# A change to a kernel

A Trainium2 kernel in Tile for eight cores. Each change is traced through the code before it is run; then its result is given, and at the end why.

## The inputs

From the reference program:

~~~python
kernel_name = 'mk_seq_preln_d1_jaxref_r4_ae2892'
~~~

The reference program's inputs, by name, type and shape, before any split over the cores:

~~~text
L0_attn_x: bfloat16 [16, 1024, 256]
L0_attn_W_omega: bfloat16 [256, 256]
L0_attn_b_omega: bfloat16 [256]
L0_attn_log_scale: bfloat16 [256]
L0_attn_ln_gamma: bfloat16 [1024]
L0_attn_ln_beta: bfloat16 [1024]
L0_attn_W1: bfloat16 [512, 1024]
L0_attn_b1: bfloat16 [512]
L0_attn_W2: bfloat16 [256, 512]
L0_attn_b2: bfloat16 [256]
L0_ffn_W1: bfloat16 [1024, 256]
L0_ffn_b1: bfloat16 [1024]
L0_ffn_W2: bfloat16 [256, 1024]
L0_ffn_b2: bfloat16 [256]
~~~

## The kernel

This version passes the check below.

~~~python
import numpy as np
import ml_dtypes
import concourse.bass as bass
import concourse.tile as tile
from concourse import mybir
from concourse.libnrt import (
    PhysicalAddress,
    get_dma_mask_from_physical,
    logical_to_physical_core_id,
)
BF = mybir.dt.bfloat16
F32 = mybir.dt.float32
I32 = mybir.dt.int32
I16 = mybir.dt.int16
ACT = mybir.ActivationFunctionType
ALU = mybir.AluOpType
PSUM = bass.MemoryType.PSUM
S = 1024
D = 256
EPS = 1e-5
TURN = 65536.0
SIN_SCALE = float(np.float32(2 * np.pi / TURN * (1 - 4e-7)))
CORES = 8
GROUPS = [
    (0, 0, 256),
    (0, 256, 384),
    (0, 640, 384),
    (1, 0, 384),
    (1, 384, 384),
    (1, 768, 256),
]
def input_shard_spec():
    every = ("core_a", "core_b", "hbm")
    return {
        "L0_attn_x": (every, None, None),
        "L0_attn_W1": (("core_a", "core_b"), None),
        "L0_attn_b1": (("core_a", "core_b"),),
        "L0_attn_W2": (every, None),
    }
def kernel(tc, ins, outs):
    nc = tc.nc
    out = outs[0]
    x = ins["L0_attn_x"]
    v, s, g, pe = nc.vector, nc.scalar, nc.gpsimd, nc.tensor
    pos = np.arange(1, S + 1, dtype=np.float64)
    ps = 1.0 / np.sqrt(pos)
    rows_np = np.stack([np.sqrt((pos - 1) / pos), ps]).astype(np.float32)
    tok = np.stack(
        [np.sqrt(pos) / 1024, ps / 1024, ps * ps / 1024, np.sqrt(pos), ps, ps], axis=-1
    )
    tok_np = tok.reshape(8, 128, 6).transpose(1, 0, 2).astype(np.float32).copy()
    rows_d = nc.inline_tensor(rows_np, name="rows_c")
    tok_d = nc.inline_tensor(tok_np, name="tok_c")
    id_d = nc.inline_tensor(np.eye(128, dtype=ml_dtypes.bfloat16), name="ident_c")
    from contextlib import ExitStack
    with ExitStack() as st:
        cp = st.enter_context(tc.tile_pool(name="consts", bufs=1))
        wn = st.enter_context(tc.tile_pool(name="wnat", bufs=1))
        sp = st.enter_context(tc.tile_pool(name="work", bufs=2))
        sm = st.enter_context(tc.tile_pool(name="small", bufs=3))
        po = st.enter_context(tc.tile_pool(name="outp", bufs=1))
        pmm = st.enter_context(tc.tile_pool(name="pmm", bufs=3, space=PSUM))
        ptr = st.enter_context(tc.tile_pool(name="ptr", bufs=1, space=PSUM))
        ptk = st.enter_context(tc.tile_pool(name="ptk", bufs=2, space=PSUM))
        pom = st.enter_context(tc.tile_pool(name="pom", bufs=2, space=PSUM))
        xt = {}
        def load_x(gi, eng):
            b, t0, n = GROUPS[gi]
            k = n // 128
            t = cp.tile([128, k, D], BF, name=f"x{gi}")
            eng.dma_start(
                out=t[:], in_=x[b, t0 : t0 + n, :].rearrange("(i p) d -> p i d", p=128)
            )
            xt[gi] = t
        pid = nc.sync.partition_id()
        load_x(0, nc.sync)
        wo_n = wn.tile([128, 2, 256], BF, name="wo_n")
        s.dma_start(
            out=wo_n[:], in_=ins["L0_attn_W_omega"].rearrange("(h p) d -> p h d", p=128)
        )
        def colvec(name, k, eng):
            t = wn.tile([128, k], BF, name=f"cv_{name}")
            eng.dma_start(out=t[:], in_=ins[name].rearrange("(k p) -> p k", p=128))
            return t
        ls_c = colvec("L0_attn_log_scale", 2, s)
        bo_c = colvec("L0_attn_b_omega", 2, s)
        ident = cp.tile([128, 128], BF, name="ident")
        nc.sync.dma_start(out=ident[:], in_=id_d[:, :])
        half = pid % 2
        w1_n = wn.tile([128, 2, 512], BF, name="w1_n")
        ga_r = wn.tile([128, 2, 512], BF, name="ga_r")
        be_r = wn.tile([128, 2, 512], BF, name="be_r")
        for q in range(2):
            ks = bass.ds((half if q == 0 else 1 - half) * 512, 512)
            nc.sync.dma_start(out=w1_n[:, q, :], in_=ins["L0_attn_W1"][:, ks])
            for t, nm in ((ga_r, "L0_attn_ln_gamma"), (be_r, "L0_attn_ln_beta")):
                nc.sync.dma_start(out=t[:, q, :], in_=ins[nm][ks].partition_broadcast(128))
        tokc = cp.tile([128, 8, 6], F32, name="tokc")
        nc.sync.dma_start(out=tokc[:], in_=tok_d[:, :, :])
        ratio = cp.tile([128, S], F32, name="ratio")
        btab = cp.tile([128, 2, S], F32, name="btab")
        nc.sync.dma_start(
            out=btab[:, 1, :256], in_=rows_d[1:2, :256].partition_broadcast(128)
        )
        f1_n = wn.tile([128, 2048], BF, name="f1_n")
        nc.sync.dma_start(
            out=f1_n[:].rearrange("p (m k) -> p m k", m=8),
            in_=ins["L0_ffn_W1"].rearrange("(p m) k -> p m k", p=128),
        )
        f2_n = wn.tile([128, 2048], BF, name="f2_n")
        nc.sync.dma_start(
            out=f2_n[:].rearrange("p (m k) -> p m k", m=2),
            in_=ins["L0_ffn_W2"].rearrange("(p m) k -> p m k", p=128),
        )
        b1_c = wn.tile([128, 1], BF, name="b1_c")
        s.dma_start(out=b1_c[:], in_=ins["L0_attn_b1"].rearrange("(p o) -> p o", o=1))
        w2_n = wn.tile([32, 512], BF, name="w2_n")
        s.dma_start(out=w2_n[:], in_=ins["L0_attn_W2"][:, :])
        f_n = wn.tile([128, 2, 256], BF, name="f_n")
        nc.sync.dma_start(
            out=f_n[:, 0, :], in_=ins["L0_ffn_W1"][bass.ds(pid * 128, 128), :]
        )
        nc.sync.dma_start(
            out=f_n[:, 1, :].rearrange("p (h k) -> p h k", h=2),
            in_=ins["L0_ffn_W2"].rearrange("(h p) k -> p h k", p=128)[
                :, :, bass.ds(pid * 128, 128)
            ],
        )
        nc.sync.dma_start(out=ratio[:, :256], in_=rows_d[0:1, :256].partition_broadcast(128))
        load_x(1, nc.sync)
        b2r = cp.tile([128, 256], BF, name="b2r")
        s.dma_start(out=b2r[:], in_=ins["L0_attn_b2"][:].partition_broadcast(128))
        nc.sync.dma_start(
            out=btab[:, 1, 256:], in_=rows_d[1:2, 256:].partition_broadcast(128)
        )
        nc.sync.dma_start(out=ratio[:, 256:], in_=rows_d[0:1, 256:].partition_broadcast(128))
        fb1_r = wn.tile([8, 128], BF, name="fb1_r")
        nc.sync.dma_start(out=fb1_r[:], in_=ins["L0_ffn_b1"].rearrange("(k p) -> k p", p=128))
        fb2r = cp.tile([128, 256], BF, name="fb2r")
        nc.sync.dma_start(out=fb2r[:], in_=ins["L0_ffn_b2"][:].partition_broadcast(128))
        for gi in range(2, len(GROUPS)):
            load_x(gi, nc.sync)
        ones_b = cp.tile([128, 1], BF, name="ones_b")
        v.memset(ones_b[:], 1.0)
        ones_f = cp.tile([128, 128], F32, name="ones_f")
        v.memset(ones_f[:], 1.0)
        halfpi = cp.tile([128, 1], F32, name="halfpi")
        v.memset(halfpi[:], float(np.pi / 2))
        mhalf = cp.tile([128, 8], F32, name="mhalf")
        v.memset(mhalf[:], -0.5)
        w = {}
        els = cp.tile([128, 2], F32, name="els")
        bvec = cp.tile([128, 2], F32, name="bvec")
        w1x = wn.tile([128, 1152], BF, name="w1x")
        g.memset(w1x[:, 1024:], 0.0)
        FW, F1O, F2O, W2O = 1280, 640, 896, 1152
        pay = cp.tile([128, FW], BF, name="pay")
        wcat = cp.tile([128, CORES, FW], BF, name="wcat")
        def transpose_blocks(dst_evac, blocks, width):
            t = pmm.tile([128, 1024], BF, name="tr", tag="mm")
            for off, n, src in blocks:
                pe.transpose(t[:, off : off + n], src, ident[:n, :n])
            dst_evac(t[:, :width])
        def prep_vec():
            s.activation(els[:], ls_c[:], ACT.Exp)
            v.tensor_scalar(
                out=els[:], in0=els[:], scalar1=float(TURN / (2 * np.pi)), scalar2=None,
                op0=ALU.mult,
            )
            v.tensor_tensor(out=bvec[:], in0=els[:], in1=bo_c[:], op=ALU.mult)
        def prep_btab(a, b):
            for h in range(2):
                g.tensor_scalar(
                    out=btab[:, h, a:b], in0=btab[:, 1, a:b], scalar1=bvec[:, h : h + 1],
                    scalar2=0.0, op0=ALU.mult, op1=ALU.add,
                )
        def prep_wo():
            wo_s = wn.tile([128, 2, 256], BF, name="wo_s")
            for h in range(2):
                v.tensor_scalar(
                    out=wo_s[:, h, :], in0=wo_n[:, h, :], scalar1=els[:, h : h + 1],
                    scalar2=None, op0=ALU.mult,
                )
            woT = cp.tile([128, 2, 256], BF, name="woT")
            transpose_blocks(
                lambda p: s.copy(out=woT[:].rearrange("p a b -> p (a b)"), in_=p),
                [
                    (kd * 256 + e * 128, 128, wo_s[:, e, kd * 128 : (kd + 1) * 128])
                    for kd in range(2)
                    for e in range(2)
                ],
                512,
            )
            w["woT"] = woT
        def prep_w1():
            sums = wn.tile([128, 4], F32, name="sums")
            junk = wn.tile([128, 1024], BF, name="junk1")
            flat = lambda t: t[:].rearrange("p q k -> p (q k)")
            v.scalar_tensor_tensor(
                out=w1x[:, :1024], in0=flat(w1_n), scalar=1.0, in1=flat(ga_r),
                op0=ALU.mult, op1=ALU.mult, accum_out=sums[:, 0:1],
            )
            v.scalar_tensor_tensor(
                out=junk[:], in0=flat(w1_n), scalar=1.0, in1=flat(be_r),
                op0=ALU.mult, op1=ALU.mult, accum_out=sums[:, 1:2],
            )
            v.tensor_scalar(
                out=sums[:, 2:3], in0=sums[:, 0:1], scalar1=1.0 / 1024, scalar2=None, op0=ALU.mult
            )
            v.tensor_scalar(
                out=w1x[:, :512], in0=w1x[:, :512], scalar1=sums[:, 2:3], scalar2=None,
                op0=ALU.subtract,
            )
            v.tensor_tensor(out=sums[:, 3:4], in0=sums[:, 1:2], in1=b1_c[:], op=ALU.add)
            v.tensor_copy(out=w1x[:, 1024:1025], in_=sums[:, 3:4])
            v.tensor_tensor(
                out=w1x[:, 1025:1026], in0=sums[:, 3:4], in1=w1x[:, 1024:1025], op=ALU.subtract
            )
        def prep_w1_tr():
            transpose_blocks(
                lambda p: s.copy(out=pay[:, :F1O], in_=p),
                [
                    (j * 128, 128, w1x[:, k * 128 : (k + 1) * 128])
                    for j, k in enumerate((0, 1, 2, 3, 8))
                ],
                F1O,
            )
        asum = wn.tile([128, 2], F32, name="asum")
        fq = wn.tile([128, 2, 256], BF, name="fq")
        def prep_abs1():
            ajunk = wn.tile([128, 2048], BF, name="ajunk")
            s.activation(ajunk[:], f1_n[:], ACT.Abs, accum_out=asum[:, 0:1])
        def prep_abs2():
            v.tensor_reduce(
                out=asum[:, 1:2], in_=f2_n[:], axis=mybir.AxisListType.X, op=ALU.add,
                apply_absolute_value=True,
            )
        def prep_quant():
            aps = ptr.tile([128, 4], F32, name="aps", tag="tr")
            pe.matmul(aps[:, 0:2], ones_f[:], asum[:], start=True, stop=True)
            th = wn.tile([128, 4], F32, name="th")
            c = 0.5 / float(1024 * 256)
            for q, sg in enumerate((1.0, -1.0)):
                v.tensor_scalar(
                    out=th[:, 2 * q : 2 * q + 2], in0=aps[:, 0:2], scalar1=sg * c,
                    scalar2=sg * 0.5 * EPS, op0=ALU.mult, op1=ALU.add,
                )
            lo = wn.tile([128, 2, 256], BF, name="qlo")
            hi = wn.tile([128, 2, 256], BF, name="qhi")
            for q in range(2):
                v.tensor_scalar(
                    out=hi[:, q, :], in0=f_n[:, q, :], scalar1=th[:, q : q + 1], scalar2=None,
                    op0=ALU.is_gt,
                )
                v.tensor_scalar(
                    out=lo[:, q, :], in0=f_n[:, q, :], scalar1=th[:, 2 + q : 3 + q],
                    scalar2=None, op0=ALU.is_lt,
                )
            v.tensor_tensor(out=fq[:], in0=hi[:], in1=lo[:], op=ALU.subtract)
        def prep_f_tr():
            transpose_blocks(
                lambda p: s.copy(out=pay[:, F1O:], in_=p),
                [(q * 128, 128, fq[:, q // 2, (q % 2) * 128 :][:, :128]) for q in range(4)]
                + [(512 + k * 32, 32, w2_n[:, k * 128 : (k + 1) * 128]) for k in range(4)],
                FW - F1O,
            )
        def gather_weights():
            inc = cc.remote_dma_broadcast_einops(
                wcat[:], pay[:], remote_sem=cc.sems[NG], repeat="R p f -> S p R f"
            )
            cc.wait_inc(cc.sems[NG], inc, acquire=[wcat[:]])
        def prep_bias():
            cps = ptr.tile([128, 16], F32, name="cps", tag="tr")
            for m in range(4):
                pe.matmul(
                    cps[:, m : m + 1], wcat[:, 2 * m, 512:F1O], ones_b[:],
                    start=True, stop=True,
                )
            c1 = cp.tile([128, 4], F32, name="c1")
            v.tensor_copy(out=c1[:], in_=cps[:, :4])
            w["c1"] = c1
        def prep_fb1():
            t = pmm.tile([128, 1024], BF, name="tr", tag="mm")
            pe.transpose(t[:, :8], fb1_r[:], ident[:8, :8])
            fb1 = cp.tile([128, 8], F32, name="fb1")
            v.tensor_copy(out=fb1[:], in_=t[:, :8])
            w["fb1"] = fb1
        G = {gi: {} for gi in range(len(GROUPS))}
        NG = len(GROUPS)
        LAST = NG - 1
        def dims(gi):
            b, t0, N = GROUPS[gi]
            return t0, N, N // 128, t0 // 128
        def a_ln(gi):
            t0, N, k, i0 = dims(gi)
            xg = xt[gi]
            bst = sm.tile([128, 4, 6], F32, name="bst", tag="bst")
            mv = sm.tile([128, 4, 2], F32, name="mv", tag="mv")
            for i in range(k):
                v.bn_stats(out=bst[:, i, :], in_=xg[:, i, :])
            for i in range(k):
                v.bn_aggr(out=mv[:, i, :], in_=bst[:, i, :])
            sc = sm.tile([128, 8, 4], F32, name="sc", tag="sc")
            ve, rstd, rp, nmean, r1, nb2, v1, t1 = (sc[:, j, :k] for j in range(8))
            mean, var = mv[:, :k, 0], mv[:, :k, 1]
            g.tensor_scalar(out=ve, in0=var, scalar1=1.0, scalar2=EPS, op0=ALU.mult, op1=ALU.add)
            g.tensor_tensor(out=rstd, in0=ve, in1=mhalf[:, :k], op=ALU.pow)
            v.tensor_scalar(out=nmean, in0=mean, scalar1=-1.0, scalar2=None, op0=ALU.mult)
            G[gi].update(r1=r1, nb2=nb2, v1=v1, t1=t1, rstd=rstd, rp=rp, nmean=nmean, var=var)
        def a_xp(gi):
            t0, N, k, i0 = dims(gi)
            xg, q = xt[gi], G[gi]
            e = v if gi == 0 else g
            e.tensor_tensor(out=q["rp"], in0=q["rstd"], in1=tokc[:, i0 : i0 + k, 4], op=ALU.mult)
            xp = sp.tile([128, 4, D], BF, name="xp", tag="xp", bufs=2)
            for i in range(k):
                e.tensor_scalar(
                    out=xp[:, i, :], in0=xg[:, i, :], scalar1=q["nmean"][:, i : i + 1],
                    scalar2=q["rp"][:, i : i + 1], op0=ALU.add, op1=ALU.mult,
                )
            q["xp"] = xp
            r1, nb2, v1, t1, rstd, nmean, var = (
                q[n] for n in ("r1", "nb2", "v1", "t1", "rstd", "nmean", "var")
            )
            g.tensor_scalar(out=r1, in0=rstd, scalar1=1.0, scalar2=1.0, op0=ALU.mult, op1=ALU.add)
            g.tensor_tensor(out=nb2, in0=nmean, in1=rstd, op=ALU.mult)
            g.tensor_tensor(out=t1, in0=rstd, in1=rstd, op=ALU.mult)
            g.tensor_tensor(out=t1, in0=t1, in1=var, op=ALU.mult)
            g.tensor_scalar(out=v1, in0=t1, scalar1=0.25, scalar2=EPS, op0=ALU.mult, op1=ALU.add)
        def a_xres(gi):
            t0, N, k, i0 = dims(gi)
            xg, q = xt[gi], G[gi]
            xres = sp.tile([128, 4, D], BF, name="xres", tag="xres", bufs=3)
            for i in range(k):
                g.tensor_scalar(
                    out=xres[:, i, :], in0=xg[:, i, :], scalar1=q["r1"][:, i : i + 1],
                    scalar2=q["nb2"][:, i : i + 1], op0=ALU.mult, op1=ALU.add,
                )
                g.tensor_tensor(out=xres[:, i, :], in0=xres[:, i, :], in1=b2r[:], op=ALU.add)
            q["xres"] = xres
        def a_tr(gi):
            t0, N, k, i0 = dims(gi)
            xp = G[gi]["xp"]
            xpT = sp.tile([128, 2, 512], BF, name="xpT", tag="xpT")
            tp = ptr.tile([128, 2, 512], BF, name="tp", tag="tr")
            for i in range(k):
                for h in range(2):
                    pe.transpose(
                        tp[:, h, i * 128 : (i + 1) * 128], xp[:, i, h * 128 : (h + 1) * 128], ident[:]
                    )
            s.copy(out=xpT[:, :, :N], in_=tp[:, :, :N])
            G[gi]["xpT"] = xpT
        def a_om(gi, h):
            t0, N, k, i0 = dims(gi)
            xpT = G[gi]["xpT"]
            if h == 0:
                G[gi]["phi"] = sp.tile([128, 2, 512], I32, name="phi", tag="phi")
            phi = G[gi]["phi"]
            if True:
                om = pom.tile([128, 512], F32, name="om", tag="om")
                for kd in range(2):
                    pe.matmul(
                        om[:, :N], w["woT"][:, kd, h * 128 : (h + 1) * 128], xpT[:, kd, :N],
                        start=kd == 0, stop=kd == 1,
                    )
                init = 0.0
                if t0:
                    pN = GROUPS[gi - 1][2]
                    init = G[gi - 1]["phi"][:, h, pN - 1 : pN]
                v.tensor_tensor_scan(
                    phi[:, h, :N], btab[:, h, t0 : t0 + N], om[:, :N], init, ALU.add, ALU.add
                )
        def a_sin(gi):
            t0, N, k, i0 = dims(gi)
            phi = G[gi]["phi"]
            low = phi[:].bitcast(I16).rearrange("p h (n two) -> p h n two", two=2)[:, :, :N, 0]
            cs = sp.tile([128, 2, 2, 512], BF, name="cs", tag="cs")
            ab = sp.tile([128, 2, 512], F32, name="ab", tag="ab", bufs=1)
            s.activation(ab[:, :, :N], low, ACT.Abs)
            s.activation(cs[:, 0, :, :N], ab[:, :, :N], ACT.Sin, scale=-SIN_SCALE, bias=halfpi[:])
            s.activation(cs[:, 1, :, :N], low, ACT.Sin, scale=SIN_SCALE)
            G[gi]["cs"] = cs
        def a_cm(gi):
            t0, N, k, i0 = dims(gi)
            cs, xpT = G[gi]["cs"], G[gi]["xpT"]
            cm = sp.tile([128, 2, 2, 512], BF, name="cm", tag="cm")
            for j in range(2):
                v.tensor_tensor(
                    out=cm[:, j, :, :N], in0=cs[:, j, :, :N], in1=xpT[:, :, :N], op=ALU.mult
                )
            G[gi]["cm"] = cm
            G[gi]["Y"] = sp.tile([128, 2, 2, 512], BF, name="Y", tag="Y")
            G[gi]["Y2"] = sp.tile([128, 2, 2, 512], BF, name="Y2", tag="Y2", bufs=1)
        def a_y(gi, j):
            t0, N, k, i0 = dims(gi)
            cm, Y = G[gi]["cm"], G[gi]["Y"]
            for h in range(2):
                init = 0.0
                if t0:
                    pN = GROUPS[gi - 1][2]
                    init = G[gi - 1]["Y"][:, j, h, pN - 1 : pN]
                v.tensor_tensor_scan(
                    Y[:, j, h, :N], ratio[:, t0 : t0 + N], cm[:, j, h, :N], init, ALU.mult, ALU.add
                )
        def a_y2(gi, j):
            t0, N, k, i0 = dims(gi)
            s.activation(G[gi]["Y2"][:, j, :, :N], G[gi]["Y"][:, j, :, :N], ACT.Square)
        def a_ret(gi):
            t0, N, k, i0 = dims(gi)
            Y, cs = G[gi]["Y"], G[gi]["cs"]
            m1 = sp.tile([128, 2, 2, 512], BF, name="m1", tag="m1", bufs=1)
            m2 = sp.tile([128, 2, 2, 512], BF, name="m2", tag="m2", bufs=1)
            R = sp.tile([128, 2, 2, 512], BF, name="R", tag="R")
            f = lambda t: t.rearrange("p a b n -> p (a b) n")
            v.tensor_tensor(
                out=f(m1[:])[:, :, :N], in0=f(Y[:])[:, :, :N], in1=f(cs[:])[:, :, :N], op=ALU.mult
            )
            v.tensor_tensor(out=R[:, 0, :, :N], in0=m1[:, 0, :, :N], in1=m1[:, 1, :, :N], op=ALU.add)
            for j in range(2):
                v.tensor_tensor(
                    out=m2[:, j, :, :N], in0=Y[:, 1 - j, :, :N], in1=cs[:, j, :, :N], op=ALU.mult
                )
            v.tensor_tensor(out=R[:, 1, :, :N], in0=m2[:, 0, :, :N], in1=m2[:, 1, :, :N], op=ALU.subtract)
            G[gi]["R"] = R
        def a_stat(gi):
            t0, N, k, i0 = dims(gi)
            q = G[gi]
            cm, R, Y2 = q["cm"], q["R"], q["Y2"]
            ss = ptr.tile([128, 4, 4], F32, name="ss", tag="tr")
            for c, src in ((0, cm), (2, Y2), (1, R)):
                for i in range(k):
                    sl = slice(i * 128, (i + 1) * 128)
                    for u in range(4):
                        pe.matmul(
                            ss[:, i, c : c + 1], src[:, u // 2, u % 2, sl], ones_b[:],
                            start=u == 0, stop=u == 3,
                        )
            sb = sm.tile([128, 4, 8], F32, name="sb", tag="sb")
            v.tensor_tensor(out=sb[:, :k, 0:3], in0=ss[:, :k, 0:3], in1=tokc[:, i0 : i0 + k, 0:3], op=ALU.mult)
            v.tensor_tensor(out=sb[:, :k, 3], in0=sb[:, :k, 0], in1=sb[:, :k, 1], op=ALU.add)
            v.tensor_tensor(out=sb[:, :k, 5], in0=sb[:, :k, 2], in1=q["v1"], op=ALU.add)
            v.tensor_tensor(out=sb[:, :k, 4], in0=sb[:, :k, 3], in1=sb[:, :k, 3], op=ALU.mult)
            v.tensor_tensor(out=sb[:, :k, 5], in0=sb[:, :k, 5], in1=sb[:, :k, 4], op=ALU.subtract)
            g.tensor_tensor(out=sb[:, :k, 6], in0=sb[:, :k, 5], in1=mhalf[:, :k], op=ALU.pow)
            AB = sm.tile([128, 4, 2], BF, name="AB", tag="AB")
            for j in range(2):
                g.tensor_tensor(
                    out=AB[:, :k, j], in0=sb[:, :k, 6], in1=tokc[:, i0 : i0 + k, 3 + j], op=ALU.mult
                )
            q["AB"] = AB
        def a_rows(gi):
            t0, N, k, i0 = dims(gi)
            AB = G[gi]["AB"]
            rows = sp.tile([128, 2, 512], BF, name="rows", tag="rows", bufs=1)
            for j in range(2):
                rp_ = pmm.tile([128, 512], F32, name="rowp", tag="mm")
                for i in range(k):
                    pe.matmul(
                        rp_[:, i * 128 : (i + 1) * 128],
                        AB[:, i, j : j + 1].to_broadcast([128, 128]), ident[:],
                        start=True, stop=True,
                    )
                s.copy(out=rows[:, j, :N], in_=rp_[:, :N])
            G[gi]["rows"] = rows
        def a_cx(gi):
            t0, N, k, i0 = dims(gi)
            q = G[gi]
            rows = q["rows"]
            cx = sp.tile([128, 8, 512], BF, name="cx", tag="cx", bufs=2)
            for j, src in enumerate((q["cm"], q["R"])):
                v.tensor_tensor(
                    out=cx[:, 4 * j : 4 * j + 4, :N],
                    in0=src[:].rearrange("p a b n -> p (a b) n")[:, :, :N],
                    in1=rows[:, j : j + 1, :N].to_broadcast([128, 4, N]), op=ALU.mult,
                )
            q["cx"] = cx
        def m_w1(gi, m):
            t0, N, k, i0 = dims(gi)
            cx = G[gi]["cx"]
            if m == 0:
                G[gi]["h1"] = sp.tile([128, 4, 512], BF, name="h1", tag="h1", bufs=1)
            h1 = G[gi]["h1"]
            z = pmm.tile([128, 512], F32, name="z", tag="mm")
            for kk in range(8):
                pe.matmul(
                    z[:, :N], wcat[:, 2 * m + kk // 4, (kk % 4) * 128 :][:, :128], cx[:, kk, :N],
                    start=kk == 0, stop=kk == 7,
                )
            s.activation(h1[:, m, :N], z[:, :N], ACT.Gelu, bias=w["c1"][:, m : m + 1])
        def m_w2(gi):
            t0, N, k, i0 = dims(gi)
            q = G[gi]
            h1, xres = q["h1"], q["xres"]
            x1 = sp.tile([128, 4, D], BF, name="x1", tag="x1")
            bst = sm.tile([128, 4, 6], F32, name="bst2", tag="bst2")
            mv = sm.tile([128, 4, 2], F32, name="mv2", tag="mv2")
            for p in range((k + 1) // 2):
                e = min(2 * p + 2, k)
                z = ptk.tile([128, 2, 256], F32, name="zt", tag="tk")
                for i in range(2 * p, e):
                    u = i - 2 * p
                    for kk in range(4):
                        pe.matmul(
                            z[:, u, :], h1[:, kk, i * 128 : (i + 1) * 128], wcat[:, :, W2O + kk * 32 : W2O + (kk + 1) * 32],
                            start=kk == 0, stop=kk == 3,
                        )
                v.tensor_tensor(
                    out=x1[:, 2 * p : e, :], in0=z[:, : e - 2 * p, :], in1=xres[:, 2 * p : e, :],
                    op=ALU.add,
                )
            for i in range(k):
                v.bn_stats(out=bst[:, i, :], in_=x1[:, i, :])
            for i in range(k):
                v.bn_aggr(out=mv[:, i, :], in_=bst[:, i, :])
            sc = sm.tile([128, 3, 4], F32, name="sc2", tag="sc2")
            ve, rstd, nmean = (sc[:, j, :k] for j in range(3))
            g.tensor_scalar(out=ve, in0=mv[:, :k, 1], scalar1=1.0, scalar2=EPS, op0=ALU.mult, op1=ALU.add)
            g.tensor_tensor(out=rstd, in0=ve, in1=mhalf[:, :k], op=ALU.pow)
            v.tensor_scalar(out=nmean, in0=mv[:, :k, 0], scalar1=-1.0, scalar2=None, op0=ALU.mult)
            q.update(x1=x1, rstd2=rstd, nmean2=nmean)
        def m_xn(gi):
            t0, N, k, i0 = dims(gi)
            q = G[gi]
            xn = sp.tile([128, 4, D], BF, name="xn", tag="xn", bufs=1)
            for i in range(k):
                g.tensor_scalar(
                    out=xn[:, i, :], in0=q["x1"][:, i, :], scalar1=q["nmean2"][:, i : i + 1],
                    scalar2=q["rstd2"][:, i : i + 1], op0=ALU.add, op1=ALU.mult,
                )
            q["xn"] = xn
        def m_x1b(gi):
            t0, N, k, i0 = dims(gi)
            q = G[gi]
            x1b = sp.tile([128, 4, D], BF, name="x1b", tag="x1b")
            for i in range(k):
                g.tensor_tensor(out=x1b[:, i, :], in0=q["x1"][:, i, :], in1=fb2r[:], op=ALU.add)
            q["x1b"] = x1b
        def m_tr(gi):
            t0, N, k, i0 = dims(gi)
            xn = G[gi]["xn"]
            xnT = sp.tile([128, 2, 512], BF, name="xnT", tag="xnT")
            tp = ptr.tile([128, 2, 512], BF, name="tp2", tag="tr")
            for i in range(k):
                for h in range(2):
                    pe.transpose(
                        tp[:, h, i * 128 : (i + 1) * 128], xn[:, i, h * 128 : (h + 1) * 128], ident[:]
                    )
            s.copy(out=xnT[:, :, :N], in_=tp[:, :, :N])
            G[gi]["xnT"] = xnT
        def m_f1(gi, part):
            t0, N, k, i0 = dims(gi)
            xnT = G[gi]["xnT"]
            if "hf" not in G[gi]:
                G[gi]["hf"] = sp.tile([128, 8, 512], BF, name="hf", tag="hf", bufs=1)
                G[gi]["o"] = po.tile([128, k, D], BF, name=f"o{gi}")
            hf = G[gi]["hf"]
            for m in part:
                z = pmm.tile([128, 512], F32, name="zf", tag="mm")
                for kd in range(2):
                    pe.matmul(
                        z[:, :N], wcat[:, m, F1O + kd * 128 : F1O + (kd + 1) * 128], xnT[:, kd, :N],
                        start=kd == 0, stop=kd == 1,
                    )
                s.activation(hf[:, m, :N], z[:, :N], ACT.Relu, bias=w["fb1"][:, m : m + 1])
        def m_f2(gi, part):
            t0, N, k, i0 = dims(gi)
            q = G[gi]
            hf, o, x1b = q["hf"], q["o"], q["x1b"]
            a, b = part * k // 2, (part + 1) * k // 2
            z = ptk.tile([128, 2, 256], F32, name="zo", tag="tk")
            for i in range(a, b):
                for kk in range(8):
                    pe.matmul(
                        z[:, i - a, :], hf[:, kk, i * 128 : (i + 1) * 128], wcat[:, kk, F2O:W2O],
                        start=kk == 0, stop=kk == 7,
                    )
            v.tensor_tensor(out=o[:, a:b, :], in0=z[:, : b - a, :], in1=x1b[:, a:b, :], op=ALU.add)
        recv = [
            nc.dram_tensor(f"rv{gi}", [CORES - 1, n, D], BF)
            for gi, (_, _, n) in enumerate(GROUPS)
        ]
        with tc.collective(
            replica_groups=[list(range(CORES))],
            shared_outs=[wcat[:]] + [r[:, :, :] for r in recv],
            sems=len(GROUPS) + 1,
        ) as cc, tc.manual_schedule():
            def arms():
                for arm in tc.SwitchCoreId([mybir.EngineType.Pool], n=512):
                    lg = arm.logical
                    base = lg - lg % CORES
                    node = arm.node_id_4 & 1
                    root = logical_to_physical_core_id(base, node, trn_type="TRN2")
                    yield arm, base, lg % CORES, node, root
            def send(gi):
                o = G[gi]["o"]
                b, t0, N = GROUPS[gi]
                nc.sync.dma_start(
                    out=out[b, t0 : t0 + N, :].rearrange("(i p) d -> p i d", p=128), in_=o[:]
                )
                for arm, base, r, node, root in arms():
                    if r:
                        pa = PhysicalAddress.from_phys(root, node_id=arm.node_id_4)
                        cc.remote_dma(
                            recv[gi][r - 1].rearrange("(i p) d -> p i d", p=128), o[:], remote_sem=cc.sems[gi],
                            pid=pa.pnc, routing_id=pa.rid,
                            dma_engine_mask=get_dma_mask_from_physical(arm.pa.phys, root),
                        )
            def collect(gi):
                b, t0, N = GROUPS[gi]
                for arm, base, r, node, root in arms():
                    if r == 0:
                        total = 0
                        for q in range(1, CORES):
                            src = logical_to_physical_core_id(base + q, node, trn_type="TRN2")
                            total += bin(get_dma_mask_from_physical(src, root)).count("1")
                        cc.wait_entry_barrier(synchronizes=[recv[gi][:, :, :]])
                        cc.wait_inc(cc.sems[gi], total, acquire=[recv[gi][:, :, :]])
                with tc.If(pid == 0):
                    nc.sync.dma_start(
                        out=out[2 + b :: 2, t0 : t0 + N, :].rearrange("q n d -> q (n d)"),
                        in_=recv[gi][:, :, :].rearrange("q n d -> q (n d)"),
                    )
            def has(i):
                return 0 <= i < NG
            def period(i):
                F, M = has(i), has(i - 1)
                P1, P2, P3 = (has(i + j) for j in (1, 2, 3))
                if P1:
                    a_cm(i + 1)
                    a_y(i + 1, 0)
                if F:
                    m_w1(i, 0)
                if M:
                    m_tr(i - 1)
                if P1:
                    a_y(i + 1, 1)
                if F:
                    m_w1(i, 1)
                if P2:
                    a_tr(i + 2)
                if P1:
                    a_xres(i + 1)
                    a_ret(i + 1)
                if M:
                    m_f1(i - 1, (0, 1))
                if F:
                    m_w1(i, 2)
                if P2:
                    a_om(i + 2, 0)
                    a_om(i + 2, 1)
                if M:
                    m_f1(i - 1, (2, 3))
                if F:
                    m_w1(i, 3)
                if P1:
                    a_y2(i + 1, 0)
                    a_y2(i + 1, 1)
                if P3:
                    a_ln(i + 3)
                    a_xp(i + 3)
                if M:
                    m_f1(i - 1, (4, 5))
                if P1:
                    a_stat(i + 1)
                if M:
                    m_f1(i - 1, (6, 7))
                if P2:
                    a_sin(i + 2)
                if F:
                    m_w2(i)
                if P1:
                    a_rows(i + 1)
                if M:
                    m_f2(i - 1, 0)
                if F:
                    m_xn(i)
                if P1:
                    a_cx(i + 1)
                if F:
                    m_x1b(i)
                if M:
                    m_f2(i - 1, 1)
                if M:
                    send(i - 1)
                if has(i - 2):
                    collect(i - 2)
            prep_vec()
            prep_wo()
            a_ln(0)
            prep_btab(0, 256)
            a_xp(0)
            a_tr(0)
            prep_w1()
            a_om(0, 0)
            a_om(0, 1)
            prep_abs1()
            prep_w1_tr()
            a_sin(0)
            prep_abs2()
            prep_quant()
            prep_f_tr()
            gather_weights()
            a_ln(1)
            a_xp(1)
            prep_btab(256, S)
            prep_fb1()
            a_cm(0)
            a_y(0, 0)
            a_tr(1)
            a_y(0, 1)
            a_y2(0, 0)
            a_y2(0, 1)
            a_ret(0)
            a_om(1, 0)
            a_om(1, 1)
            a_ln(2)
            a_stat(0)
            a_sin(1)
            a_rows(0)
            a_cx(0)
            a_xres(0)
            a_xp(2)
            prep_bias()
            for i in range(NG + 1):
                period(i)
            collect(NG - 1)
~~~

## The check

Each version is built for the chip and then run in the instruction-level simulator with its race detector on. The run must end, and the outputs must be finite and agree with the reference within bounds. A version can fail by a data race, a semaphore race, a deadlock, NaN or inf, wrong values, a read of memory that it has not written, or a refusal by the build. The simulator fills memory that was never written with NaN and refuses most reads of bytes that still belong to an earlier tile. Tile gives a tile its slot at its first write; tiles of one tag take their slots in the order in which the code first writes them, while other ready work may be reordered; a deadlock over slots is found when the kernel is built. The race detector takes semaphore waits and drains, with what follows from them, as order. Queue order serves between TensorE's matmuls and transposes, except in the row-tile case below; on another engine it does not order a compute instruction's write after an earlier compute instruction's read, whatever the distance. It also counts as data races, when nothing orders them, two engines on one PSUM bank and 32-partition quadrant, reads included; two matmuls from different row tiles of one tiling mode into one bank and quadrant; and two Pool instructions in which different Q7 cores both read or both write the same 16 partitions, the cores being counted from each operand's start partition. A wait on an engine's compute instruction covers its earlier compute instructions. Most reads of SBUF or PSUM bytes last written under another tensor's name are refused, padding included.

## Change 1, to the kernel above

~~~diff
--- before.py
+++ after.py
@@ -35,6 +35,7 @@
         "L0_attn_x": (every, None, None),
         "L0_attn_W1": (("core_a", "core_b"), None),
         "L0_attn_b1": (("core_a", "core_b"),),
+        "L0_attn_ln_beta": ("hbm",),
         "L0_attn_W2": (every, None),
     }
 def kernel(tc, ins, outs):
@@ -86,36 +87,10 @@
         bo_c = colvec("L0_attn_b_omega", 2, s)
         ident = cp.tile([128, 128], BF, name="ident")
         nc.sync.dma_start(out=ident[:], in_=id_d[:, :])
-        half = pid % 2
-        w1_n = wn.tile([128, 2, 512], BF, name="w1_n")
-        ga_r = wn.tile([128, 2, 512], BF, name="ga_r")
-        be_r = wn.tile([128, 2, 512], BF, name="be_r")
-        for q in range(2):
-            ks = bass.ds((half if q == 0 else 1 - half) * 512, 512)
-            nc.sync.dma_start(out=w1_n[:, q, :], in_=ins["L0_attn_W1"][:, ks])
-            for t, nm in ((ga_r, "L0_attn_ln_gamma"), (be_r, "L0_attn_ln_beta")):
-                nc.sync.dma_start(out=t[:, q, :], in_=ins[nm][ks].partition_broadcast(128))
-        tokc = cp.tile([128, 8, 6], F32, name="tokc")
-        nc.sync.dma_start(out=tokc[:], in_=tok_d[:, :, :])
         ratio = cp.tile([128, S], F32, name="ratio")
         btab = cp.tile([128, 2, S], F32, name="btab")
-        nc.sync.dma_start(
-            out=btab[:, 1, :256], in_=rows_d[1:2, :256].partition_broadcast(128)
-        )
-        f1_n = wn.tile([128, 2048], BF, name="f1_n")
-        nc.sync.dma_start(
-            out=f1_n[:].rearrange("p (m k) -> p m k", m=8),
-            in_=ins["L0_ffn_W1"].rearrange("(p m) k -> p m k", p=128),
-        )
-        f2_n = wn.tile([128, 2048], BF, name="f2_n")
-        nc.sync.dma_start(
-            out=f2_n[:].rearrange("p (m k) -> p m k", m=2),
-            in_=ins["L0_ffn_W2"].rearrange("(p m) k -> p m k", p=128),
-        )
-        b1_c = wn.tile([128, 1], BF, name="b1_c")
-        s.dma_start(out=b1_c[:], in_=ins["L0_attn_b1"].rearrange("(p o) -> p o", o=1))
-        w2_n = wn.tile([32, 512], BF, name="w2_n")
-        s.dma_start(out=w2_n[:], in_=ins["L0_attn_W2"][:, :])
+        tokc = cp.tile([128, 8, 6], F32, name="tokc")
+        vrow = wn.tile([20, 128], BF, name="vrow")
         f_n = wn.tile([128, 2, 256], BF, name="f_n")
         nc.sync.dma_start(
             out=f_n[:, 0, :], in_=ins["L0_ffn_W1"][bass.ds(pid * 128, 128), :]
@@ -126,19 +101,43 @@
                 :, :, bass.ds(pid * 128, 128)
             ],
         )
+        nc.sync.dma_start(out=tokc[:], in_=tok_d[:, :, :])
+        load_x(1, nc.sync)
+        nc.sync.dma_start(
+            out=btab[:, 1, :256], in_=rows_d[1:2, :256].partition_broadcast(128)
+        )
+        half = pid % 2
+        w1_n = wn.tile([128, 2, 512], BF, name="w1_n")
+        for q in range(2):
+            hq = half if q == 0 else 1 - half
+            nc.sync.dma_start(
+                out=w1_n[:, q, :], in_=ins["L0_attn_W1"][:, bass.ds(hq * 512, 512)]
+            )
+            nc.sync.dma_start(
+                out=vrow[4 * q : 4 * q + 4, :],
+                in_=ins["L0_attn_ln_gamma"].rearrange("(k p) -> k p", p=128)[bass.ds(hq * 4, 4), :],
+            )
+        g.dma_start(
+            out=vrow[8:12, :], in_=ins["L0_attn_ln_beta"].rearrange("(k p) -> k p", p=128)
+        )
+        g.dma_start(
+            out=vrow[12:20, :], in_=ins["L0_ffn_b1"].rearrange("(k p) -> k p", p=128)
+        )
+        b1_c = wn.tile([128, 1], BF, name="b1_c")
+        g.dma_start(out=b1_c[:], in_=ins["L0_attn_b1"].rearrange("(p o) -> p o", o=1))
+        w2_n = wn.tile([32, 512], BF, name="w2_n")
+        nc.sync.dma_start(out=w2_n[:], in_=ins["L0_attn_W2"][:, :])
         nc.sync.dma_start(out=ratio[:, :256], in_=rows_d[0:1, :256].partition_broadcast(128))
-        load_x(1, nc.sync)
-        b2r = cp.tile([128, 256], BF, name="b2r")
-        s.dma_start(out=b2r[:], in_=ins["L0_attn_b2"][:].partition_broadcast(128))
         nc.sync.dma_start(
             out=btab[:, 1, 256:], in_=rows_d[1:2, 256:].partition_broadcast(128)
         )
         nc.sync.dma_start(out=ratio[:, 256:], in_=rows_d[0:1, 256:].partition_broadcast(128))
-        fb1_r = wn.tile([8, 128], BF, name="fb1_r")
-        nc.sync.dma_start(out=fb1_r[:], in_=ins["L0_ffn_b1"].rearrange("(k p) -> k p", p=128))
+        load_x(2, nc.sync)
+        b2r = cp.tile([128, 256], BF, name="b2r")
+        nc.sync.dma_start(out=b2r[:], in_=ins["L0_attn_b2"][:].partition_broadcast(128))
         fb2r = cp.tile([128, 256], BF, name="fb2r")
         nc.sync.dma_start(out=fb2r[:], in_=ins["L0_ffn_b2"][:].partition_broadcast(128))
-        for gi in range(2, len(GROUPS)):
+        for gi in range(3, len(GROUPS)):
             load_x(gi, nc.sync)
         ones_b = cp.tile([128, 1], BF, name="ones_b")
         v.memset(ones_b[:], 1.0)
@@ -151,9 +150,7 @@
         w = {}
         els = cp.tile([128, 2], F32, name="els")
         bvec = cp.tile([128, 2], F32, name="bvec")
-        w1x = wn.tile([128, 1152], BF, name="w1x")
-        g.memset(w1x[:, 1024:], 0.0)
-        FW, F1O, F2O, W2O = 1280, 640, 896, 1152
+        FW, F1O, F2O, W2O = 1156, 516, 772, 1028
         pay = cp.tile([128, FW], BF, name="pay")
         wcat = cp.tile([128, CORES, FW], BF, name="wcat")
         def transpose_blocks(dst_evac, blocks, width):
@@ -161,7 +158,9 @@
             for off, n, src in blocks:
                 pe.transpose(t[:, off : off + n], src, ident[:n, :n])
             dst_evac(t[:, :width])
+        dummy = wn.tile([128, 2], F32, name="dummy")
         def prep_vec():
+            s.activation(dummy[:, 0:1], halfpi[:], ACT.Exp)
             s.activation(els[:], ls_c[:], ACT.Exp)
             v.tensor_scalar(
                 out=els[:], in0=els[:], scalar1=float(TURN / (2 * np.pi)), scalar2=None,
@@ -192,52 +191,80 @@
                 512,
             )
             w["woT"] = woT
+        vec = cp.tile([128, 20], F32, name="vec")
+        vecb = cp.tile([128, 20], BF, name="vecb")
+        w1T = wn.tile([128, 1024], BF, name="w1T")
+        ps1 = {}
+        def prep_w1_tr():
+            t = pmm.tile([128, 1024], BF, name="tr", tag="mm")
+            pe.transpose(t[:, :20], vrow[:], ident[:20, :20])
+            v.tensor_copy(out=vec[:], in_=t[:, :20])
+            v.tensor_copy(out=vecb[:], in_=t[:, :20])
+            transpose_blocks(
+                lambda p: s.copy(out=w1T[:], in_=p),
+                [
+                    (k * 128, 128, w1_n[:, k // 4, (k % 4) * 128 :][:, :128])
+                    for k in range(8)
+                ],
+                1024,
+            )
+        def prep_w1_mean():
+            gm = wn.tile([128, 8], BF, name="gm")
+            v.tensor_scalar(
+                out=gm[:], in0=vec[:, 0:8], scalar1=1.0 / 1024, scalar2=None, op0=ALU.mult
+            )
+            t = pmm.tile([128, 512], F32, name="mps", tag="mm")
+            for k in range(8):
+                pe.matmul(
+                    t[:, :128], gm[:, k : k + 1].to_broadcast([128, 128]),
+                    w1T[:, k * 128 : (k + 1) * 128], start=k == 0, stop=k == 7,
+                )
+            u = ptr.tile([128, 16], F32, name="cps", tag="tr")
+            for k in range(4):
+                pe.matmul(
+                    u[:, 0:1], w1T[:, k * 128 : (k + 1) * 128], vecb[:, 8 + k : 9 + k],
+                    start=k == 0, stop=k == 3,
+                )
+            ps1["mean"], ps1["c"] = t, u
         def prep_w1():
-            sums = wn.tile([128, 4], F32, name="sums")
-            junk = wn.tile([128, 1024], BF, name="junk1")
-            flat = lambda t: t[:].rearrange("p q k -> p (q k)")
+            for k in range(4):
+                v.scalar_tensor_tensor(
+                    out=pay[:, k * 128 : (k + 1) * 128], in0=w1T[:, k * 128 : (k + 1) * 128],
+                    scalar=vec[:, k : k + 1], in1=ps1["mean"][:, :128],
+                    op0=ALU.mult, op1=ALU.subtract,
+                )
+            c = wn.tile([128, 1], F32, name="chalf")
             v.scalar_tensor_tensor(
-                out=w1x[:, :1024], in0=flat(w1_n), scalar=1.0, in1=flat(ga_r),
-                op0=ALU.mult, op1=ALU.mult, accum_out=sums[:, 0:1],
-            )
-            v.scalar_tensor_tensor(
-                out=junk[:], in0=flat(w1_n), scalar=1.0, in1=flat(be_r),
-                op0=ALU.mult, op1=ALU.mult, accum_out=sums[:, 1:2],
-            )
-            v.tensor_scalar(
-                out=sums[:, 2:3], in0=sums[:, 0:1], scalar1=1.0 / 1024, scalar2=None, op0=ALU.mult
-            )
-            v.tensor_scalar(
-                out=w1x[:, :512], in0=w1x[:, :512], scalar1=sums[:, 2:3], scalar2=None,
-                op0=ALU.subtract,
-            )
-            v.tensor_tensor(out=sums[:, 3:4], in0=sums[:, 1:2], in1=b1_c[:], op=ALU.add)
-            v.tensor_copy(out=w1x[:, 1024:1025], in_=sums[:, 3:4])
+                out=c[:], in0=b1_c[:], scalar=0.5, in1=ps1["c"][:, 0:1],
+                op0=ALU.mult, op1=ALU.add,
+            )
+            v.tensor_copy(out=pay[:, 512:513], in_=c[:])
             v.tensor_tensor(
-                out=w1x[:, 1025:1026], in0=sums[:, 3:4], in1=w1x[:, 1024:1025], op=ALU.subtract
-            )
-        def prep_w1_tr():
-            transpose_blocks(
-                lambda p: s.copy(out=pay[:, :F1O], in_=p),
-                [
-                    (j * 128, 128, w1x[:, k * 128 : (k + 1) * 128])
-                    for j, k in enumerate((0, 1, 2, 3, 8))
-                ],
-                F1O,
+                out=pay[:, 513:514], in0=c[:], in1=pay[:, 512:513], op=ALU.subtract
             )
         asum = wn.tile([128, 2], F32, name="asum")
+        part = wn.tile([1, 2], F32, name="part")
+        parts = wn.tile([1, CORES, 2], F32, name="parts")
         fq = wn.tile([128, 2, 256], BF, name="fq")
-        def prep_abs1():
-            ajunk = wn.tile([128, 2048], BF, name="ajunk")
-            s.activation(ajunk[:], f1_n[:], ACT.Abs, accum_out=asum[:, 0:1])
-        def prep_abs2():
-            v.tensor_reduce(
-                out=asum[:, 1:2], in_=f2_n[:], axis=mybir.AxisListType.X, op=ALU.add,
-                apply_absolute_value=True,
-            )
+        def prep_abs():
+            for q in range(2):
+                v.tensor_reduce(
+                    out=asum[:, q : q + 1], in_=f_n[:, q, :], axis=mybir.AxisListType.X,
+                    op=ALU.add, apply_absolute_value=True,
+                )
+            t = ptr.tile([128, 16], F32, name="aps", tag="tr")
+            pe.matmul(t[0:1, 0:2], ones_f[:, 0:1], asum[:], start=True, stop=True)
+            v.tensor_copy(out=part[:], in_=t[0:1, 0:2])
+            inc = cc.remote_dma_broadcast_einops(
+                parts[:], part[:], remote_sem=cc.sems[NG + 1], repeat="R p f -> S p R f"
+            )
+            cc.wait_inc(cc.sems[NG + 1], inc, acquire=[parts[:]])
         def prep_quant():
-            aps = ptr.tile([128, 4], F32, name="aps", tag="tr")
-            pe.matmul(aps[:, 0:2], ones_f[:], asum[:], start=True, stop=True)
+            aps = ptr.tile([128, 16], F32, name="aps2", tag="tr")
+            for c in range(CORES):
+                pe.matmul(
+                    aps[:, 0:2], ones_f[0:1, :], parts[:, c, :], start=c == 0, stop=c == CORES - 1
+                )
             th = wn.tile([128, 4], F32, name="th")
             c = 0.5 / float(1024 * 256)
             for q, sg in enumerate((1.0, -1.0)):
@@ -270,21 +297,16 @@
             )
             cc.wait_inc(cc.sems[NG], inc, acquire=[wcat[:]])
         def prep_bias():
-            cps = ptr.tile([128, 16], F32, name="cps", tag="tr")
-            for m in range(4):
-                pe.matmul(
-                    cps[:, m : m + 1], wcat[:, 2 * m, 512:F1O], ones_b[:],
-                    start=True, stop=True,
+            ca = wn.tile([128, 2, 4], F32, name="ca")
+            cv = wcat[:].rearrange("p (m two) f -> p two m f", two=2)
+            for q in range(2):
+                v.tensor_tensor(
+                    out=ca[:, q, :], in0=cv[:, q, :, 512], in1=cv[:, q, :, 513], op=ALU.add
                 )
             c1 = cp.tile([128, 4], F32, name="c1")
-            v.tensor_copy(out=c1[:], in_=cps[:, :4])
+            v.tensor_tensor(out=c1[:], in0=ca[:, 0, :], in1=ca[:, 1, :], op=ALU.add)
             w["c1"] = c1
-        def prep_fb1():
-            t = pmm.tile([128, 1024], BF, name="tr", tag="mm")
-            pe.transpose(t[:, :8], fb1_r[:], ident[:8, :8])
-            fb1 = cp.tile([128, 8], F32, name="fb1")
-            v.tensor_copy(out=fb1[:], in_=t[:, :8])
-            w["fb1"] = fb1
+            w["fb1"] = vec[:, 12:20]
         G = {gi: {} for gi in range(len(GROUPS))}
         NG = len(GROUPS)
         LAST = NG - 1
@@ -581,8 +603,8 @@
         ]
         with tc.collective(
             replica_groups=[list(range(CORES))],
-            shared_outs=[wcat[:]] + [r[:, :, :] for r in recv],
-            sems=len(GROUPS) + 1,
+            shared_outs=[wcat[:], parts[:]] + [r[:, :, :] for r in recv],
+            sems=len(GROUPS) + 2,
         ) as cc, tc.manual_schedule():
             def arms():
                 for arm in tc.SwitchCoreId([mybir.EngineType.Pool], n=512):
@@ -622,17 +644,17 @@
                     )
             def has(i):
                 return 0 <= i < NG
-            def period(i):
+            def period(i, skip=()):
                 F, M = has(i), has(i - 1)
                 P1, P2, P3 = (has(i + j) for j in (1, 2, 3))
-                if P1:
+                if P1 and not skip:
                     a_cm(i + 1)
                     a_y(i + 1, 0)
                 if F:
                     m_w1(i, 0)
                 if M:
                     m_tr(i - 1)
-                if P1:
+                if P1 and not skip:
                     a_y(i + 1, 1)
                 if F:
                     m_w1(i, 1)
@@ -657,11 +679,12 @@
                     a_y2(i + 1, 1)
                 if P3:
                     a_ln(i + 3)
-                    a_xp(i + 3)
                 if M:
                     m_f1(i - 1, (4, 5))
                 if P1:
                     a_stat(i + 1)
+                if P3:
+                    a_xp(i + 3)
                 if M:
                     m_f1(i - 1, (6, 7))
                 if P2:
@@ -684,43 +707,47 @@
                     send(i - 1)
                 if has(i - 2):
                     collect(i - 2)
+            a_ln(0)
             prep_vec()
             prep_wo()
-            a_ln(0)
             prep_btab(0, 256)
+            s.activation(dummy[:, 1:2], halfpi[:], ACT.Sin)
             a_xp(0)
             a_tr(0)
-            prep_w1()
+            prep_abs()
+            a_ln(1)
+            a_xp(1)
             a_om(0, 0)
             a_om(0, 1)
-            prep_abs1()
             prep_w1_tr()
+            prep_w1_mean()
+            a_tr(1)
+            prep_btab(256, S)
             a_sin(0)
-            prep_abs2()
+            prep_w1()
             prep_quant()
             prep_f_tr()
             gather_weights()
-            a_ln(1)
-            a_xp(1)
-            prep_btab(256, S)
-            prep_fb1()
+            a_om(1, 0)
+            a_om(1, 1)
+            a_sin(1)
             a_cm(0)
             a_y(0, 0)
-            a_tr(1)
             a_y(0, 1)
             a_y2(0, 0)
             a_y2(0, 1)
             a_ret(0)
-            a_om(1, 0)
-            a_om(1, 1)
             a_ln(2)
             a_stat(0)
-            a_sin(1)
+            a_cm(1)
+            a_y(1, 0)
             a_rows(0)
             a_cx(0)
             a_xres(0)
             a_xp(2)
+            a_y(1, 1)
             prep_bias()
-            for i in range(NG + 1):
+            period(0, skip=("cm",))
+            for i in range(1, NG + 1):
                 period(i)
             collect(NG - 1)
~~~

### Trace

1. The hunks in the diff's order, without judgement.
 - The shard spec gains `"L0_attn_ln_beta": ("hbm",)`.
 - The loads are reordered. `ga_r`, `be_r`, `f1_n`, `f2_n` and `fb1_r` go, and `vrow` [20, 128] arrives, with some DMAs now issued from `g`.
 - `w1x` and its memset go. `FW, F1O, F2O, W2O` become 1156, 516, 772, 1028, which resizes `pay` and `wcat`.
 - `dummy` activations are added.
 - `prep_w1_tr`, `prep_w1_mean` and `prep_w1` replace the old W1 path. They use tags `mm` (3 banks) and `tr` (1 bank) and write `pay` directly.
 - `prep_abs` computes a partial sum and broadcasts it into `parts` on `cc.sems[NG + 1]`. `prep_quant` sums eight parts.
 - `prep_bias` reads columns 512 and 513 of `wcat`, and `w["fb1"]` becomes `vec[:, 12:20]`.
 - `shared_outs` gains `parts[:]`, and the semaphore count becomes NG + 2 = 8.
 - `period` gains `skip`, `a_xp(i + 3)` moves behind `a_stat`, and the prologue is reordered.

2. Does the beta shard fit its rows? `vrow[8:12, :]` takes "(k p) -> k p" with p=128, so it needs 512 elements. The spec splits the 1024 elements in two over `hbm`. W1 and b1 are split over `core_a`, `core_b` only, and `m_w1` uses cores 2m and 2m+1 as the two halves of row block m. So `hbm` is the `pid % 2` axis and the beta half matches `half`. The rows of `vrow` are 0..3 and 4..7 gamma (own half first), 8..11 beta and 12..19 ffn_b1. All 20 are written before `pe.transpose(t[:, :20], vrow[:], ident[:20, :20])`. The output has 20 bf16 columns, an even run, so each lands at its own address.

3. Is the W1 algebra preserved? `w1T[:, k*128:]` holds features on partitions and rows o on columns. The mean matmul uses `gm[:, k : k + 1].to_broadcast([128, 128])`. It gives the sum over f of gamma[f]/1024 · W1[o, f] on every partition, over k = 0..7, hence both halves. `prep_w1` then forms w1T·gamma − mean for k = 0..3, the own half. The only PSUM tensor input is `ps1["mean"]`, so the Trainium skill's limit (PSUM page) of one PSUM tensor input per Vector instruction holds.

4. Is the bias right? Each core computes half of W1·beta plus 0.5·b1 and splits it into `pay` columns 512 (rounded) and 513 (remainder). `prep_bias` adds 512 and 513 for q = 0 and q = 1, then adds the two halves. Two halves of b1 make one b1. `vec[:, 12 + m]` is ffn_b1[m·128 + p], as `m_f1` wants. The values are equivalent.

5. Is the quantiser's threshold right? Core r holds rows r·128.. of ffn_W1 and columns r·128.. of ffn_W2 in `f_n`, so eight partials cover each matrix once. `t[0:1, 0:2]` is the partition sum, copied to `part`. `prep_quant` runs c = 0, 1, …, 7 with K = 1, `start` at c = 0 and `stop` at c = 7, all in row tile 0, so one accumulation group stands. `parts` is acquired by `wait_inc` on `sems[7]`, and 8 semaphores exist, so the index is within bounds. How the broadcast helper treats one partition is not printed.

6. Can tag `tr` with one slot lock up? First writes run: `tp` of a_tr(0), `aps`, `cps` in `prep_w1_mean`, `tp` of a_tr(1), `aps2`. The tile `cps` is read in `prep_w1` through `ps1["c"]`, and that call comes after `a_tr(1)` in the code. So a_tr(1)'s transposes wait for a later Vector read. That read needs `b1_c`, `cps` and earlier Vector work: the `a_om(0, ...)` scans, the `vec` copies, and the STT over `w1T` and `mps`. `w1T` comes from a Scalar copy placed before a_tr(1)'s copy, and `mps` from matmuls placed before the transposes. None of these needs a_tr(1) or work queued behind it, so there is no cycle. A strict global issue order would be a risk, but `tc.manual_schedule()` fixes only the order on each engine.

7. Does the `mm` tag or the other reordered work lock? `mps` is read in `prep_w1`, before `prep_f_tr` takes the next `mm` tile, and three slots exist. `cm`, `Y` and `cs` hold two groups each: group 0 and group 1 are live, and group 2 begins after `a_cx(0)` and `a_ret(0)`. `sc` has three slots, and a_ln(3) comes after `a_xres(0)` and `a_stat(0)`. `period(0, skip=("cm",))` drops exactly a_cm(1), a_y(1, 0) and a_y(1, 1), all done in the prologue. The init for group 1 reads `Y` of group 0, complete by `a_y(0, 1)`. This closes.

8. Do the new column offsets tile `pay`? F1O 516 + 256 = 772 = F2O, + 256 = 1028 = W2O, + 128 = 1156 = FW. `prep_f_tr` writes `pay[:, F1O:]`, width 640, from blocks covering 0..639. All reads of `wcat` (0..511, 512, 513, 516..1155) agree with this.

9. Who writes every byte of `pay` before the gather? `prep_w1` writes `pay[:, k * 128 : (k + 1) * 128]` for k = 0 (0..127), k = 2 (256..383) and k = 3 (384..511). It then writes `pay[:, 512:513]` and `pay[:, 513:514]`. `prep_f_tr` begins at 516. Columns 514 and 515, four bytes on each of 128 partitions, have no writer.

10. Could a memset or an evacuation cover them? The old version evacuated the whole `pay[:, :F1O]` from a transpose, and its `g.memset(w1x[:, 1024:], 0.0)` gave the padding a value. Both lines are removed. The tile line is `pay = cp.tile([128, FW], BF, name="pay")`, with no fill after it.

11. Are those columns read? `gather_weights` sends `wcat[:], pay[:]` with "R p f -> S p R f", so the source access is all of 0..1155 on all partitions. The broadcast reads columns 514 and 515, which were never written, on every core and every schedule. No arithmetic takes them afterwards: `prep_bias` stops at 513 and `m_f1` starts at 516. So the outputs would not carry the NaN fill, but the DMA itself reads the unwritten bytes.

12. Remaining places. The `dummy` activations read `halfpi`, set by a memset, and Exp and Sin of π/2 are finite. The moved `a_xp(i + 3)` still follows its `a_ln` and precedes the next period's `a_tr`. SBUF use shrinks.

13. Weighing. The certain fault is the unwritten two-column gap at 514..515, read by the weight broadcast. The slot dependence of step 6 is only possible and has no cycle. The forecast is a refusal of a never-written read at `gather_weights`. The alternative reading is that the same bytes are reported as NaN on the way. A pass would need the simulator to let the unused columns through the copy.

Verdict before the run: it reads memory that it has not written, or goes out of bounds (chance of passing: 14 in 100).

### Result

The version read memory that it had not written, or went out of bounds.

~~~text
concourse.bass_interp.WorkerFailure: Worker process crashed during simulation: 1 (exit code 1), 2 (exit code 1), 3 (exit code 1), 4 (exit code 1), 5 (exit code 1), 6 (exit code 1), 7 (exit code 1), 8 (exit code 1)
Worker 1 raised RuntimeError: Attempt to read data for sbuf tensor pay_180 (id: 32) accessed memory that's partially uninitialized
(The other workers' errors are in this exception's `raised`, and on stderr.)
~~~

## Trying a fix

Steps 9 to 11 found it. The message's `pay_180` is the tile `pay`, and "partially uninitialized" matches columns 514 and 515: `prep_w1` stops at 513, `prep_f_tr` starts at `F1O` = 516, and `gather_weights` sends all 1156 columns. A repair has to give those two columns a value before the send.

~~~diff
--- before.py
+++ after.py
@@ -153,4 +153,5 @@
         FW, F1O, F2O, W2O = 1156, 516, 772, 1028
         pay = cp.tile([128, FW], BF, name="pay")
+        v.memset(pay[:, 514:F1O], 0.0)
         wcat = cp.tile([128, CORES, FW], BF, name="wcat")
         def transpose_blocks(dst_evac, blocks, width):
~~~

The memset fills columns 514 and 515, and the other writers cover 0..513 and 516..1155, so the broadcast source is whole. The memset overlaps no other write, needs no semaphore by hand and adds no space. What remains is what the stop may have hidden: the one-partition broadcast of `part`, a race in the reordered prologue, or the values. The small broadcast came before this read in the code, which favours it. Chance of passing: 77 in 100.

The patched version passed the check.

The pass confirms that the two unwritten columns were the fault, and shows that in this run neither the one-partition broadcast of `part` nor the values hid a second one; the patched version was not run on a chip. The memset cures the read by giving the bytes a defined value before the send. It gives up no part of the change and costs one small Vector write.

## Why change 1 failed

The rule comes from the check's text: most reads of memory that was never written are refused, even where no arithmetic uses the bytes. Before the change one copy into `pay[:, :F1O]`, then 640 columns wide, left no gap. It was fed by transposes whose padding came from `g.memset(w1x[:, 1024:], 0.0)`.

On a chip the stale bytes would only travel: `prep_bias` reads 512 and 513, and the other printed uses of `wcat` are 0..511 and 516..1155. Nothing consumes 514 or 515, so only the checker objects (not run on a chip).

The trace in hindsight. The trace's forecast was right, and steps 9 to 11 decided it. Step 9's list of writers is incomplete: it leaves out k = 1, columns 128..255, which the loop over `range(4)` in `prep_w1` also writes. The gap is not affected.

Step 6 holds: the `tr` tiles are first written in the order it lists, and `cps` is read by Vector work needing nothing from a_tr(1). PE work queued behind a_tr(1) is not needed by that read either.

Step 5 left the helper's one-partition handling open; the patched version keeps `parts` unchanged and passed, which settles it for the simulator. The build of change 1 had already settled the slot doubt. Step 13's alternative, NaN on the way, did not occur.

To carry over. When a buffer that one wide copy filled is instead filled by several narrow writes, lay the written column ranges end to end and compare them with any later whole-tile read, alignment padding included.
